# A change to a kernel

A Trainium2 kernel in raw Bass. Each change is traced through the code before it is run; then its result is given, and at the end why.

## The kernel

This version passes the check below. Parts that the changes do not touch are left out, as marked.

~~~python
from contextlib import ExitStack
import numpy as np
import concourse.bass as bass
from concourse import mybir
FP32 = mybir.dt.float32
BF16 = mybir.dt.bfloat16
INT32 = mybir.dt.int32
ALU = mybir.AluOpType
ACT = mybir.ActivationFunctionType
AX = mybir.AxisListType
P = 128
T = 256
D = 128
TT = T // P
H, DH = 16, 8
PAIRS = H // 2
BLK = P + T
E, HID = 8, 128
# ... lines 19 to 27 left out
K_ROWS = 96
VW = 32
CENTER = float(1.0 / np.e)
LOWER = float(0.5 - np.log(4.0 / 3.0))
UPPER = 0.5
ROUND = 1.5 * 2.0 ** 22
A1_SCALE = 16.0 / DH ** 0.5
# ... lines 35 to 40 stand in the diff
    def mark(self, ins):
        ins.then_inc(self.sem, 1)
        self.k += 1
    def wait(self):
        self.eng.wait_ge(self.sem, self.n * self.per_seq + self.k)
    def close(self):
        assert self.k == self.per_seq, (self.sem, self.k, self.per_seq)
def build(nc, B, x, wq0, wk0, wv0, bq0, bk0, bv0, wo0, bo0, wg, wu, wd, wr, temp,
          wq1, wk1, wv1, wo1, slopes, power, fg, fu, fd, out):
    ctx = ExitStack()
    with ctx:
# ... lines 52 to 57 left out
        WQ = {"a0": sb("wq0_sb", [P, D]), "a1": sb("wq1_sb", [P, D])}
        WK = {"a0": sb("wk0_sb", [P, D]), "a1": sb("wk1_sb", [P, D])}
        WV = {"a0": sb("wv0_sb", [P, D]), "a1": sb("wv1_sb", [P, D])}
        WO = {"a0": sb("wo0_sb", [P, D]), "a1": sb("wo1_sb", [P, D])}
# ... lines 62 to 65 left out
        Wg = sb("Wg", [P, E, HID])
        Wu = sb("Wu", [P, E, HID])
        Wd = sb("Wd", [P, E, D])
        Wr = sb("Wr", [P, E])
        tempb = sb("tempb", [P, 1])
        ntinv = sb("ntinv", [P, 1])
# ... lines 72 to 79 left out
        tri = sb("tri", [P, E, E])
# ... lines 81 to 86 left out
        work = sb("work", [P, (RING0 + RING1 + RRING) * PAIR_COLS + 2 * E * T])
# ... lines 88 to 98 left out
        xT = [sb(f"xT{i}", [P, T]) for i in range(4)]
# ... lines 100 to 122 left out
        eneg = sb("eneg", [P, TT, E])
        inh = sb("inh", [P, TT, E])
        dist = sb("dist", [P, TT, E])
        zone = sb("zone", [P, TT, E])
        wexp = sb("wexp", [P, TT, E])
        fbx = sb("fbx", [P, TT, E])
        wsum = sb("wsum", [P, TT])
        noex = sb("noex", [P, TT])
        cgt = sb("cgt", [P, TT, E, E])
        ceq = sb("ceq", [P, TT, E, E])
        cnt = sb("cnt", [P, TT, E])
        wts = sb("wts", [P, TT, E])
        experts_work = work[:, len(pair) * PAIR_COLS:].rearrange("p (s c) -> p s c", s=2)
        sg = experts_work[:, 0].rearrange("p (e t) -> p e t", e=E)
        hg = experts_work[:, 1].rearrange("p (e t) -> p e t", e=E)
# ... lines 138 to 146 left out
        SC = [ps("sc0", [P, 2, 512]), ps("sc1", [P, 2, 512])]
        OT = ps("ot", [P, 2, 512])
        MA = ps("mm_a", [P, 512])
        MB = ps("mm_b", [P, 512])
        MM = {"a0": MA, "a1": MB}
# ... lines 152 to 160 left out
        x_ready = [None, sem("x_a0_ready"), sem("x_f0_ready"), sem("x_a1_ready")]
# ... lines 162 to 165 left out
        xT_ready = [sem(f"xT{i}_ready") for i in range(4)]
        at = {}
        for a in ("a0", "a1"):
            for s in ("qk_made", "qk_copied", "parts_ready", "v_made", "v_ready", "rows_landed", "split_step", "scored", "p_exp",
                      "p_ready", "p_used", "ot_copied", "ot_turned", "on_ready", "on_turned", "onT_ready",
                      "projected", "dve_step"):
                at[a, s] = sem(f"{a}_{s}")
# ... lines 173 to 186 left out
        s_eneg = sem("f0_eneg_ready")
        s_dist = sem("f0_dist_ready")
        s_wexp = sem("f0_wexp_ready")
        s_gate = sem("f0_gate_made")
        s_silu = sem("f0_silu_ready")
# ... lines 192 to 200 left out
        f1_copied = sem("f1_gate_up_copied")
        f1_silu = sem("f1_silu_ready")
        f1_hm = sem("f1_h_product_ready")
        f1_hq = sem("f1_hq_ready")
        f1_hturned = sem("f1_h_turned")
        f1_hT = sem("f1_hT_ready")
        f1_down = sem("f1_down_made")
        f1_y = sem("f1_y_ready")
# ... lines 209 to 213 left out
        def active(n):
            return not isinstance(n, int) or 0 <= n < B
        def count(n, per=1, k=None):
            k = per if k is None else k
            return max(0, min(n * per + k, B * per)) if isinstance(n, int) else n * per + k
        def run_bodies(eng, body):
            first, last = min(LAG + 1, B - LEAD), B - LEAD
            for i in range(-LEAD, first):
                body(i)
            if first < last:
                with eng.Fori(first, last) as i:
                    body(i)
            for i in range(max(first, last), B + LAG):
# ... lines 227 to 230 left out
        loads = [(WQ["a0"], wq0), (WK["a0"], wk0), (WV["a0"], wv0), (WO["a0"], wo0), (bq, bq0), (bk, bk0),
                 (bv, bv0.partition_broadcast(P)), (bo, bo0.partition_broadcast(P)), (Wg, wg), (Wu, wu), (Wd, wd),
                 (Wr, wr), (tempb, temp.partition_broadcast(P)), (pw, power.partition_broadcast(P)),
# ... lines 234 to 236 left out
        def _(sp):
# ... lines 238 to 260 left out
            def stack(a, n):
                sp.wait_ge(at[a, "parts_ready"], count(n))
                settle(sp)
                sp.wait_ge(at[a, "scored"], count(n - 1, PAIRS))
                settle(sp)
                for t, (i, j) in enumerate(TERMS):
                    r = t * DH
                    sp.dma_start(QS[a][r:r + DH], qkp[a][:, i, 0:T]).then_inc(at[a, "rows_landed"], 16)
                    sp.dma_start(KS[a][r:r + DH], qkp[a][:, j, T:2 * T]).then_inc(at[a, "rows_landed"], 16)
                if a == "a0":
                    sp.dma_start(QS[a][QK_ROWS:QK_ROWS + 3], QS["a1"][K_ROWS - 3:K_ROWS]).then_inc(at[a, "rows_landed"], 16)
            def stack_max(n):
                sp.wait_ge(s_mT, count(n))
                settle(sp)
                sp.dma_start(QS["a0"][QK_ROWS:QK_ROWS + 3], mT[:]).then_inc(s_m_landed, 16)
            def store(n):
                sp.wait_ge(f1_y, count(n))
# ... lines 278 to 293 stand in the diff
        def _(pe):
            mm, turn = nc.tensor.matmul, nc.tensor.transpose
            pe.wait_ge(const_ready, 1)
            k = 0
            pe.wait_ge(setup_dve, 2)
            for g in range(2):
                turns = [turn(MM[("a0", "a1")[g]][:, c * FP:(c + 1) * FP], fgu[:, g, c, :], ident[0:FP, 0:FP])
                         for c in range(4)]
                turns[-1].then_inc(setup_T, 1)
            for c, w in enumerate(FC):
                last = turn(OT[0:w, 0, c * P:(c + 1) * P], fdn[:, c * P:c * P + w], ident[:])
            last.then_inc(setup_T, 1)
# ... lines 306 to 308 left out
            def turn_x(i, n, bank):
                pe.wait_ge(xh_ready[i], count(n))
                for t in range(TT):
                    last = turn(bank[:, t * P:(t + 1) * P], xh[i][:, t, :], ident[:])
                last.then_inc(xh_turned[i], 1)
            def make_qk(a, n):
                i = 0 if a == "a0" else 2
                bank = MM[a]
                pe.wait_ge(xT_ready[i], count(n))
                mm(bank[:, 0:P], WQ[a][:], xT[i][:, P:T], start=True, stop=True)
                mm(bank[:, P:T], WQ[a][:], xT[i][:, 0:P], start=True, stop=True)
                mm(bank[:, T:2 * T], WK[a][:], xT[i][:], start=True, stop=True).then_inc(at[a, "qk_made"], 1)
            def make_v(a, n):
                i = 0 if a == "a0" else 2
                pe.wait_ge(at[a, "qk_copied"], count(n, 2))
                if a == "a0":
                    pe.wait_ge(x_ready[1], count(n - 1))
                for t in range(TT):
                    last = mm(MM[a][:, t * D:(t + 1) * D], xT[i][:, t * P:(t + 1) * P], WV[a][:], start=True, stop=True)
                last.then_inc(at[a, "v_made"], 1)
            def max_scores(n, h):
                q, k, o = QS["a0"], KS["a0"], MA
# ... lines 331 to 337 stand in the diff
                mm(diag, identb[:], causal[:, None, :].to_broadcast([P, 2, P]), start=True, stop=False,
                   skip_group_check=True)
                mm(o[:, 0:P], q[:, h, P:T], k[:, h, 0:P], start=False, stop=False, skip_group_check=True)
                last = mm(o[:, P:BLK], q[:, h, 0:P], k[:, h, :], start=False, stop=True, skip_group_check=True)
                last.then_inc(s_max_scored, 1)
            def turn_max(n):
                pe.wait_ge(s_mparts, count(n))
                settle(pe)
                bank = MA[0:3 * H, 0:P].bitcast(BF16)
                for t in range(TT):
                    last = turn(bank[:, t * P:(t + 1) * P], mparts[:, t].rearrange("p c h -> p (c h)"), identb[:])
                last.then_inc(s_m_turned, 1)
            def scores(a, n, p, slot):
                q, k = QS[a], KS[a]
                for j in range(2):
                    h, o = 2 * p + j, SC[slot][:, j]
                    mm(o[:, 0:T], k[:, h, 0:P], q[:, h, :], start=True, stop=True)
                    last = mm(o[:, T:BLK], k[:, h, P:T], q[:, h, 0:P], start=True, stop=True)
                last.then_inc(at[a, "scored"], 1)
            def scores0(n, p):
                if p == 0:
                    pe.wait_ge(s_m_landed, 16 * count(n))
                    pe.wait_ge(s_silu, count(n - 1, 2))
                else:
                    pe.wait_ge(at["a0", "p_exp"], count(n, PAIRS, p))
                scores("a0", n, p, 1)
            def scores1(n, p):
                if p == 0:
                    pe.wait_ge(at["a1", "rows_landed"], 16 * count(n, 12))
                    pe.wait_ge(x_ready[2], count(n + 1, 2))
                elif p == 1:
                    pe.wait_ge(at["a0", "p_exp"], count(n + 2, PAIRS))
                else:
                    pe.wait_ge(s_g, count(n, PAIRS, p - 1))
                scores("a1", n, p, p % 2)
            def values(a, n, p):
                if p == 0:
                    pe.wait_ge(at[a, "v_ready"], count(n))
                    pe.wait_ge(at[("a1", "on_ready") if a == "a0" else ("a0", "on_ready")], count(n - 3 if a == "a0" else n + 2))
                pe.wait_ge(at[a, "p_ready"], count(n, PAIRS, p + 1))
                pt = PT[a][p % len(PT[a])]
                for t in range(TT):
                    for j in range(2):
# ... lines 381 to 384 left out
                        last = mm(o[:, 0:cols], V[a][:, t, h, :], src, start=t == 0, stop=t == 1,
                                  tile_position=(0, c))
                last.then_inc(at[a, "p_used"], 1)
            def turn_out(a, n):
                pe.wait_ge(at[a, "ot_copied"], count(n))
                for t in range(TT):
# ... lines 391 to 406 stand in the diff
                last.then_inc(at[a, "projected"], 1)
# ... lines 408 to 414 stand in the diff
                for e in range(4 * half, 4 * half + 4):
                    o = SC[half][:, (e // 2) % 2, (e % 2) * T:(e % 2 + 1) * T]
                    last = mm(o, Wg[:, e, :], xT[1][:], start=True, stop=True)
                last.then_inc(s_gate, 1)
            def ups(n, u):
                if u < 2:
                    pe.wait_ge(s_silu, count(n, 2, 1))
                else:
                    pe.wait_ge(s_h, count(n, 4, u - 1))
                for e in (2 * u, 2 * u + 1):
                    last = mm(SC[0][:, u % 2, (e % 2) * T:(e % 2 + 1) * T], Wu[:, e, :], xT[1][:], start=True, stop=True)
                last.then_inc(s_up, 1)
            def downs(n, u):
                t, half = u // 2, u % 2
# ... lines 429 to 432 left out
                for e in range(4 * half, 4 * half + 4):
                    last = mm(SC[0][:, half, (e % 4) * D:(e % 4 + 1) * D], hg[:, e, t * P:(t + 1) * P], Wd[:, e, :],
                              start=True, stop=True)
                last.then_inc(s_down, 1)
            def f1_gate_up(n, k):
                t, g = k // 2, k % 2
                if k == 0:
                    pe.wait_ge(xT_ready[3], count(n))
                else:
                    pe.wait_ge(f1_copied, count(n, 4, k))
                mm(MB[:, 0:FH], xT[3][:, t * P:(t + 1) * P], WguT[:, g, :], start=True, stop=True).then_inc(f1_up, 1)
# ... lines 444 to 450 stand in the diff
                    last = turn(MB[0:w, c * P:(c + 1) * P], hq[:, t, c * P:c * P + w], ident[:])
                last.then_inc(f1_hturned, 1)
            def f1_project(n):
                pe.wait_ge(f1_hT, count(n, 2))
                for t in range(TT):
                    for c, w in enumerate(FC):
                        last = mm(MB[:, t * D:(t + 1) * D], hqT[0:w, t, c, :], WdT[0:w, c, :], start=(c == 0),
# ... lines 458 to 524 stand in the diff
            A = nc.scalar.activation
            nc.scalar.preload_act_table_set("natural_log_exp_and_others")
            act.wait_ge(w_loaded, 16 * N_LOADS)
            def copy_xT(i, n, bank):
                act.wait_ge(xh_turned[i], count(n))
                nc.scalar.copy(xT[i][:], bank[:, 0:T]).then_inc(xT_ready[i], 1)
            def copy_qk(a, n):
                act.wait_ge(at[a, "qk_made"], count(n))
                for j, b in enumerate((bq, bk)):
                    dst, src = qk32[a][:, j * T:(j + 1) * T], MM[a][:, j * T:(j + 1) * T]
                    if a == "a0":
                        ins = A(dst, src, ACT.Identity, bias=b[:])
                    else:
                        ins = A(dst, src, ACT.Identity, scale=A1_SCALE if j == 0 else 1.0)
                    ins.then_inc(at[a, "qk_copied"], 1)
            def copy_max(n):
                act.wait_ge(s_m_turned, count(n))
                nc.scalar.copy(mT[:], MA[0:3 * H, 0:P].bitcast(BF16)).then_inc(s_mT, 1)
            def exp_pair(n, p):
                act.wait_ge(at["a0", "scored"], count(n, PAIRS, p + 1))
                act.wait_ge(at["a0", "p_used"], count(n, PAIRS, p + 1 - RING0))
                A(PT["a0"][p % RING0][:], SC[1][:, :, 0:BLK], ACT.Exp, scale=DH ** -0.5).then_inc(at["a0", "p_exp"], 1)
            def a1_pair(n, p):
                r = rcp[p % RRING][:]
                act.wait_ge(at["a1", "scored"], count(n, PAIRS, p + 1))
                act.wait_ge(s_g, count(n, PAIRS, p + 1 - RRING))
                A(r, SC[p % 2][:, :, 0:BLK], ACT.Abs, bias=mhalf[:, 0:1]).then_inc(s_abs, 1)
                act.wait_ge(s_abs, count(n, PAIRS, p + 1))
                A(r, r, ACT.Ln, bias=1.0).then_inc(s_log, 1)
                act.wait_ge(s_log, count(n, PAIRS, p + 1))
                A(r, r, ACT.Exp, scale=-1.0).then_inc(s_rcp, 1)
            def copy_out(a, n):
                act.wait_ge(at[a, "p_used"], count(n, PAIRS))
                nc.scalar.copy(ots[a][:].rearrange("p (b c) -> p b c", b=2), OT[:]).then_inc(at[a, "ot_copied"], 1)
            def copy_onT(a, n):
                act.wait_ge(at[a, "on_turned"], count(n))
# ... lines 561 to 571 stand in the diff
                dst = (fgr, fur)[k % 2]
                nc.scalar.copy(dst[:, k // 2, :], MB[:, 0:FH]).then_inc(f1_copied, 1)
            def f1_copy_hT(n, t):
                act.wait_ge(f1_hturned, count(n, 2, t + 1))
# ... lines 576 to 630 stand in the diff
            V_ = nc.vector
            def quant(st, src, dst, cols, rows_=P, done=None):
                nb = cols // QB
                blk = lambda z: z.rearrange("p (b k) -> p b k", k=QB)
                wide = lambda z: z[0:rows_, 0:nb][:, :, None].to_broadcast([rows_, nb, QB])
                v, m = qv[:].rearrange("p t f -> p (t f)")[0:rows_, 0:cols], qm[:].rearrange("p t f -> p (t f)")[0:rows_, 0:cols]
# ... lines 637 to 663 left out
                last = V_.tensor_tensor(blk(dst), blk(v), wide(qsc), ALU.mult)
                if done is None:
                    st.mark(last)
                else:
                    last.then_inc(done, 1)
            def run(steps):
                for _ in steps:
                    pass
# ... lines 672 to 682 left out
            st.mark(V_.reciprocal(ntinv[:], tempb[:]))
            st.wait()
            st.mark(V_.tensor_scalar(ntinv[:], ntinv[:], -1.0, None, ALU.mult))
# ... lines 686 to 706 left out
            for g in range(2):
                w = fgu[:, g].rearrange("p c k -> p (c k)")
                run(quant(st, w, w, 4 * D, FP))
                st.wait()
            run(quant(st, fdn[:], fdn[:], FH))
# ... lines 712 to 714 left out
            for g in range(2):
                st.mark(V_.tensor_copy(WguT[:, g, :], MM[("a0", "a1")[g]][:, 0:FH]))
# ... lines 717 to 720 left out
            def norm(i, n):
                if i == 0:
                    dve.wait_ge(x_loaded, 16 * count(n))
                else:
                    dve.wait_ge(x_ready[i], count(n, 2 if i == 2 else 1))
                st = Steps(dve, ln_step[i], 2, n)
                for t in range(TT):
                    st.mark(V_.bn_stats(stats[i][:, t, :], X[i][:, t, :]))
                st.wait()
                settle(dve)
                V_.bn_aggr(mv[i][:, 0, :], stats[i][:, 0, :])
                V_.bn_aggr(mv[i][:, 1, :], stats[i][:, 1, :]).then_inc(mv_ready[i], 1)
                st.close()
            def split(a, n):
# ... lines 735 to 748 left out
            def copy_v(a, n):
                dve.wait_ge(at[a, "v_made"], count(n))
                dve.wait_ge(at[a, "p_used"], count(n - 1, PAIRS))
                src = MM[a][:, 0:TT * D].rearrange("p (t h d) -> p t h d", t=TT, d=DH)
                dst = V[a][:, :, :, 0:DH]
                if a == "a0":
                    bias = bv[:].rearrange("p (h d) -> p h d", d=DH)
                    for t in range(TT):
                        ins = V_.tensor_tensor(dst[:, t], src[:, t], bias, ALU.add)
                else:
                    for t in range(TT):
                        ins = V_.tensor_copy(dst[:, t], src[:, t])
                ins.then_inc(at[a, "v_ready"], 1)
            def read_max(n, h):
                dve.wait_ge(s_max_scored, count(n, H, h + 1))
                V_.tensor_reduce(mx3[:, h, :], MA[:, 0:BLK].rearrange("p (b k) -> p b k", k=P), AX.X,
                                 ALU.max).then_inc(s_max_read, 1)
# ... lines 766 to 780 left out
            def g_pair(n, p):
                dve.wait_ge(s_rcp, count(n, PAIRS, p + 1))
                dve.wait_ge(at["a1", "p_used"], count(n, PAIRS, p + 1 - RING1))
                V_.scalar_tensor_tensor(PT["a1"][p % RING1][:], SC[p % 2][:, :, 0:BLK], 0.5, rcp[p % RRING][:],
                                        ALU.max, ALU.mult).then_inc(s_g, 1)
            def normalise(a, n):
# ... lines 787 to 801 left out
            def residual(a, n):
                dve.wait_ge(at[a, "projected"], count(n))
                src = MM[a][:, 0:TT * D].rearrange("p (t d) -> p t d", d=D)
                if a == "a0":
                    dve.wait_ge(xb_ready, count(n))
                    dve.wait_ge(x_ready[2], count(n - 1, 2))
                    V_.tensor_tensor(X[1][:], src, xb[:], ALU.add).then_inc(x_ready[1], 1)
                else:
                    dve.wait_ge(x3_copied, count(n - 1))
                    V_.tensor_tensor(X[3][:], src, x2_kept[:], ALU.add).then_inc(x_ready[3], 1)
            F0 = 16 + 8
            def route_dist(n):
                st = Steps(dve, f0_step, F0, n)
                dve.wait_ge(s_eneg, count(n))
                st.mark(V_.tensor_scalar(inh[:], eneg[:], 1.0, None, ALU.add))
# ... lines 817 to 825 left out
            def route_weights(n, st):
                dve.wait_ge(s_dist, count(n))
                for t in range(TT):
                    de = dist[:, t, :, None].to_broadcast([P, E, E])
                    dj = dist[:, t, None, :].to_broadcast([P, E, E])
# ... lines 831 to 848 left out
                st.mark(V_.tensor_tensor(fbx[:], fbx[:], noex[:, :, None].to_broadcast([P, TT, E]), ALU.mult))
# ... lines 850 to 857 left out
                st.wait()
                st.mark(V_.tensor_tensor(wts[:], wexp[:], wsum[:, :, None].to_broadcast([P, TT, E]), ALU.mult))
                st.close()
            def hidden(n, u):
                dve.wait_ge(s_up, count(n, 4, u + 1))
                dve.wait_ge(s_silu, count(n, 2, u // 2 + 1))
# ... lines 864 to 870 stand in the diff
                    dve.wait_ge(x2_copied, count(n - 1))
                    dve.wait_ge(f0_step, count(n, F0))
                for e in range(4 * half, 4 * half + 4):
                    if e > 0:
                        dve.wait_ge(acc_step, count(n, TT * (E - 1), t * (E - 1) + e))
                    ins = V_.scalar_tensor_tensor(X[2][:, t, :], SC[0][:, half, (e % 4) * D:(e % 4 + 1) * D],
                                                  wts[:, t, e:e + 1], X[1 if e == 0 else 2][:, t, :], ALU.mult, ALU.add)
                    if e < E - 1:
# ... lines 879 to 884 stand in the diff
                    dve.wait_ge(x_ready[2], count(n, 2, t + 1))
                dve.sem_inc(s_comb, 1)
            FX, FQ = 9, 9
            def f1_quant_x(n):
                dve.wait_ge(xn3_ready, count(n))
                st = Steps(dve, fx_step, FX, n)
                w = xh[3][:].rearrange("p t d -> p (t d)")
                yield from quant(st, w, w, TT * D, done=xh_ready[3])
                st.close()
            def f1_quant_h(n):
                dve.wait_ge(f1_hm, count(n))
                st = Steps(dve, fq_step, FQ, n)
                w = hq[:].rearrange("p t f -> p (t f)")
                yield from quant(st, w, w, TT * FH, done=f1_hq)
                st.close()
            def f1_residual(n):
                dve.wait_ge(f1_down, count(n))
                dve.wait_ge(stored, 16 * count(n - 1))
                dve.wait_ge(x3_copied, count(n))
# ... lines 904 to 956 stand in the diff
            G = nc.gpsimd
            step = sem("setup_gpsimd")
            for k, ins in enumerate([
                G.memset(ident[:], 0.0), G.memset(causal[:], 0.0), G.memset(tri[:], 1.0), G.memset(mhalf[:], -0.5),
                G.memset(ones3[:], 1.0), G.iota(posi[:], [[1, T]], base=0, channel_multiplier=0),
                G.memset(QS["a0"][:], 0.0), G.memset(KS["a0"][:], 0.0), G.memset(QS["a1"][:], 0.0),
# ... lines 963 to 969 left out
            G.affine_select(out=tri[:], in_=tri[:], compare_op=ALU.is_gt, fill=0.0, base=0,
                            pattern=[[1, E], [-1, E]], channel_multiplier=0).then_inc(step, 1)
# ... lines 972 to 975 left out
            def apply_norm(i, n):
                pool.wait_ge(mv_ready[i], count(n))
                settle(pool)
                G.tensor_scalar(veps[i][:], mv[i][:, :, 1], 1.0, LN_EPS, ALU.mult, ALU.add).then_inc(pool_step[i], 1)
                pool.wait_ge(pool_step[i], count(n))
                G.tensor_tensor(rstd[i][:], veps[i][:], mhalf[:], ALU.pow).then_inc(rstd_ready[i], 1)
                pool.wait_ge(rstd_ready[i], count(n))
                pool.wait_ge(xh_turned[i], count(n - 1))
                settle(pool)
                for t in range(TT):
                    ins = G.tensor_scalar(xh[i][:, t, :], X[i][:, t, :], mv[i][:, t, 0:1], rstd[i][:, t:t + 1],
                                          ALU.subtract, ALU.mult)
                ins.then_inc(xn3_ready if i == 3 else xh_ready[i], 1)
            def add_bias(n):
                pool.wait_ge(x_loaded, 16 * count(n))
                pool.wait_ge(x_ready[1], count(n - 1))
                G.tensor_tensor(xb[:], X[0][:], bo[:, None, :].to_broadcast([P, TT, D]), ALU.add).then_inc(xb_ready, 1)
# ... lines 993 to 998 left out
            def mask_exp(n, p):
                pool.wait_ge(at["a0", "p_exp"], count(n, PAIRS, p + 1))
                mask(PT["a0"][p % RING0][:], zero).then_inc(at["a0", "p_ready"], 1)
            def prob_pair(n, p, square):
                pool.wait_ge(s_g, count(n, PAIRS, p + 1))
                z = PT["a1"][p % RING1]
                mask(z[:], g_masked).then_inc(s_gm, 1)
                pool.wait_ge(s_gm, count(n, PAIRS, p + 1))
# ... lines 1007 to 1011 left out
            def keep_x2(n):
                pool.wait_ge(x_ready[2], count(n, 2))
                pool.wait_ge(x_ready[3], count(n - 1))
                settle(pool)
                G.tensor_copy(x2_kept[:], X[2][:]).then_inc(x2_copied, 1)
            def keep_x3(n):
                pool.wait_ge(x_ready[3], count(n))
                pool.wait_ge(f1_y, count(n - 1))
                settle(pool)
                G.tensor_copy(x3_kept[:], X[3][:]).then_inc(x3_copied, 1)
            def f1_product(n):
                pool.wait_ge(f1_silu, count(n))
# ... lines 1024 to 1052 stand in the diff
            with pool.Else():
                run_bodies(pool, lambda i: body(i, False))
def kernel(L0_attn_x, L0_attn_W_qkv, L0_attn_b_qkv, L0_attn_W_proj, L0_attn_b_proj, L0_ffn_Wg, L0_ffn_Wu,
           L0_ffn_Wd, L0_ffn_Wr, L0_ffn_temperature, L1_attn_Wq, L1_attn_Wk, L1_attn_Wv, L1_attn_Wo,
           L1_attn_alibi_slopes, L1_attn_power, L1_ffn_w_gate, L1_ffn_w_up, L1_ffn_w_down):
    import concourse.bacc as bacc
    from concourse.bass_utils import run_bass_kernel_spmd
# ... lines 1060 to 1087 left out
~~~

## The check

Each version is built for the chip and then run in the instruction-level simulator with its race detector on. The run must end, and the outputs must be finite and agree with the reference within bounds. A version can fail by a data race, a semaphore race, a deadlock, NaN or inf, wrong values, a read of memory that it has not written, or a refusal by the build. The simulator fills memory that was never written with NaN and refuses most reads of bytes that still belong to an earlier tile. The race detector takes semaphore waits and drains, with what follows from them, as order. Queue order serves between TensorE's matmuls and transposes, except in the row-tile case below; on another engine it does not order a compute instruction's write after an earlier compute instruction's read, whatever the distance. It also counts as data races, when nothing orders them, two engines on one PSUM bank and 32-partition quadrant, reads included; two matmuls from different row tiles of one tiling mode into one bank and quadrant; and two Pool instructions in which different Q7 cores both read or both write the same 16 partitions, the cores being counted from each operand's start partition. A wait on an engine's compute instruction covers its earlier compute instructions. Most reads of SBUF or PSUM bytes last written under another tensor's name are refused, padding included.

## Change 1, to the kernel above

~~~diff
--- before.py
+++ after.py
@@ -35,6 +35,7 @@
 G_MASKED = float((np.float32(-10000.0) / np.float32(10001.0) + np.float32(1.0)) * np.float32(0.5))
 LEAD, LAG = 2, 4
 RING0, RING1, RRING = 4, 3, 2
+HEADS_AT = (0, 0, 3, 3, 3, 2, 3, 2)
 class Steps:
     def __init__(self, eng, sem, per_seq, n):
         self.eng, self.sem, self.per_seq, self.n, self.k = eng, sem, per_seq, n, 0
@@ -278,16 +279,17 @@
                 settle(sp)
                 sp.dma_start(out[n].rearrange("(t p) d -> p t d", p=P), y[:]).then_inc(stored, 16)
             def body(i):
-                if active(i - 2):
-                    stack("a1", i - 2)
-                if active(i + 1):
-                    stack("a0", i + 1)
+                nx, a0, f0, a1, t1, f1 = i + 1, i, i - 1, i - 2, i - 3, i - 4
+                if active(a1):
+                    stack("a1", a1)
+                if active(nx):
+                    stack("a0", nx)
                 if active(i + 2) and not (isinstance(i, int) and i + 2 == 0):
                     load_x(i + 2)
-                if active(i - 4):
-                    store(i - 4)
-                if active(i + 1):
-                    stack_max(i + 1)
+                if active(nx):
+                    stack_max(nx)
+                if active(f1):
+                    store(f1)
             run_bodies(sp, body)
             sp.wait_ge(stored, 16 * B)
         @block.tensor
@@ -331,7 +333,6 @@
                 if h == 0:
                     pe.wait_ge(at["a0", "rows_landed"], 16 * count(n, 13))
                     pe.wait_ge(at["a0", "v_ready"], count(n))
-                    pe.wait_ge(s_eneg, count(n - 1))
                 else:
                     pe.wait_ge(s_max_read, count(n, H, h))
                 diag = o[:, 0:2 * T].rearrange("p (b k) -> p b k", k=T)[:, :, 0:P]
@@ -391,16 +392,18 @@
                     for g in range(4):
                         last = turn(OT[:, t, g * P:(g + 1) * P], ots[a][:, g * T + (1 - t) * P:g * T + (2 - t) * P], ident[:])
                 last.then_inc(at[a, "ot_turned"], 1)
-            def project(a, n):
+            def turn_normalised(a, n):
                 bank = MM[a]
                 pe.wait_ge(at[a, "on_ready"], count(n))
                 if a == "a0":
                     pe.wait_ge(at["a0", "qk_copied"], count(n + 1, 2))
                 else:
-                    pe.wait_ge(f1_y, count(n - 2))
+                    pe.wait_ge(at["a1", "v_ready"], count(n + 1))
                 for t in range(TT):
                     last = turn(bank[:, t * P:(t + 1) * P], on[a][:, t, :], ident[:])
                 last.then_inc(at[a, "on_turned"], 1)
+            def project(a, n):
+                bank = MM[a]
                 pe.wait_ge(at[a, "onT_ready"], count(n))
                 for t in range(TT):
                     last = mm(bank[:, t * D:(t + 1) * D], onT[a][:, t * P:(t + 1) * P], WO[a][:], start=True, stop=True)
@@ -408,7 +411,7 @@
             def route(n):
                 pe.wait_ge(xT_ready[1], count(n))
                 for t in range(TT):
-                    last = mm(MA[:, t * E:(t + 1) * E], xT[1][:, t * P:(t + 1) * P], Wr[:], start=True, stop=True)
+                    last = mm(MB[:, t * E:(t + 1) * E], xT[1][:, t * P:(t + 1) * P], Wr[:], start=True, stop=True)
                 last.then_inc(s_routed, 1)
             def gates(n, half):
                 pe.wait_ge(s_g, count(n - 2, PAIRS, PAIRS - 1 + half))
@@ -444,7 +447,7 @@
             def f1_turn(n, t):
                 if t == 0:
                     pe.wait_ge(f1_hq, count(n))
-                    pe.wait_ge(f1_copied, count(n + 1, 4))
+                    pe.wait_ge(s_eneg, count(n + 4))
                 else:
                     pe.wait_ge(f1_hT, count(n, 2, 1))
                 for c, w in enumerate(FC):
@@ -458,67 +461,81 @@
                                   stop=(c == 2))
                 last.then_inc(f1_down, 1)
             def body(i):
-                nx, a0, f0, a1, f1, f1b = i + 1, i, i - 1, i - 2, i - 3, i - 4
+                nx, a0, f0, a1, t1, f1 = i + 1, i, i - 1, i - 2, i - 3, i - 4
                 if active(a1):
-                    pe.wait_ge(x_ready[3], count(a1 - 1))
+                    pe.wait_ge(f1_y, count(f1 - 1))
                     turn_x(2, a1, MB)
                 if active(nx):
                     pe.wait_ge(s_mT, count(nx - 1))
                     turn_x(0, nx, MA)
                 if active(f0):
                     gates(f0, 0)
-                    gates(f0, 1)
                 if active(a1):
                     make_qk("a1", a1)
+                if active(t1):
+                    values("a1", t1, PAIRS - 2)
+                if active(f0):
+                    gates(f0, 1)
                 if active(nx):
                     make_qk("a0", nx)
+                if active(t1):
+                    values("a1", t1, PAIRS - 1)
                 for p in range(PAIRS + 2):
                     if active(a0) and p < PAIRS:
                         scores0(a0, p)
-                    if p == 1 and active(a1):
+                    if active(a1) and p == 0:
                         make_v("a1", a1)
                     if active(f0) and p < 8:
                         ups(f0, p) if p < 4 else downs(f0, p - 4)
-                    if active(f1):
-                        if p == 2:
-                            pe.wait_ge(at["a1", "v_ready"], count(f1 + 1))
-                            turn_x(3, f1, MB)
-                        if 3 <= p < 7:
-                            f1_gate_up(f1, p - 3)
+                    if active(t1):
+                        if p == 0:
+                            turn_out("a1", t1)
+                        if p == 1:
+                            turn_normalised("a1", t1)
+                        if p == 3:
+                            project("a1", t1)
                     if active(a0) and p >= 2:
                         values("a0", a0, p - 2)
+                if active(a1):
+                    scores1(a1, 0)
                 if active(a0):
                     turn_out("a0", a0)
                 if active(a1):
-                    scores1(a1, 0)
-                if active(a0):
-                    project("a0", a0)
-                if active(a1):
                     scores1(a1, 1)
-                if active(nx):
-                    make_v("a0", nx)
-                if active(a0):
-                    pe.wait_ge(at["a0", "v_ready"], count(a0 + 1))
-                    turn_x(1, a0, MA)
-                    route(a0)
+                head = 0
                 for p in range(PAIRS):
-                    if active(nx):
-                        max_scores(nx, 2 * p)
                     if active(a1) and p + 2 < PAIRS:
                         scores1(a1, p + 2)
-                    if active(nx):
-                        max_scores(nx, 2 * p + 1)
                     if active(a1) and p >= 2:
                         values("a1", a1, p - 2)
-                    if active(f1b) and p >= 5:
-                        f1_turn(f1b, p - 5) if p < 7 else f1_project(f1b)
+                    if active(a0):
+                        if p == 0:
+                            turn_normalised("a0", a0)
+                        if p == 1:
+                            project("a0", a0)
+                    if active(nx) and p == 2:
+                        make_v("a0", nx)
+                    if active(t1):
+                        if p == 0:
+                            pe.wait_ge(x_ready[3], count(t1))
+                            turn_x(3, t1, MB)
+                        if p in (1, 2):
+                            f1_gate_up(t1, 2 * p - 2)
+                            f1_gate_up(t1, 2 * p - 1)
+                    if active(a0):
+                        if p == 3:
+                            pe.wait_ge(f1_copied, count(t1, 4))
+                            turn_x(1, a0, MB)
+                        if p == 4:
+                            route(a0)
+                    if active(nx):
+                        for _ in range(HEADS_AT[p]):
+                            max_scores(nx, head)
+                            head += 1
+                    if active(f1) and p >= 5:
+                        f1_turn(f1, p - 5) if p < 7 else f1_project(f1)
                 if active(nx):
                     turn_max(nx)
-                if active(a1):
-                    for p in range(PAIRS - 2, PAIRS):
-                        values("a1", a1, p)
-                    turn_out("a1", a1)
-                    project("a1", a1)
             run_bodies(pe, body)
         @block.scalar
         def _(act):
@@ -561,11 +578,15 @@
                 nc.scalar.copy(onT[a][:], MM[a][:, 0:T]).then_inc(at[a, "onT_ready"], 1)
             def route_exp(n):
                 act.wait_ge(s_routed, count(n))
-                A(eneg[:].rearrange("p t e -> p (t e)"), MA[:, 0:TT * E], ACT.Exp, scale=ntinv[:]).then_inc(s_eneg, 1)
+                A(eneg[:].rearrange("p t e -> p (t e)"), MB[:, 0:TT * E], ACT.Exp, scale=ntinv[:]).then_inc(s_eneg, 1)
             def route_weights(n):
                 act.wait_ge(s_dist, count(n))
                 A(wexp[:], dist[:], ACT.Exp, scale=-10.0)
                 A(fbx[:], dist[:], ACT.Exp, scale=-1.0 / 0.3).then_inc(s_wexp, 1)
+            def silu_gates(n, half):
+                act.wait_ge(s_gate, count(n, 2, half + 1))
+                A(sg[:, 4 * half:4 * half + 4, :].rearrange("p (b e) t -> p b (e t)", b=2), SC[half][:],
+                  ACT.Silu).then_inc(s_silu, 1)
             def f1_copy(n, k):
                 act.wait_ge(f1_up, count(n, 4, k + 1))
                 act.wait_ge(f1_hm, count(n - 1))
@@ -576,55 +597,54 @@
                 nc.scalar.copy(hqT[:, t, 0:2, :], MB[:, 0:2 * P].rearrange("p (c k) -> p c k", k=P))
                 nc.scalar.copy(hqT[0:FC[2], t, 2, :], MB[0:FC[2], 2 * P:3 * P]).then_inc(f1_hT, 1)
             def body(i):
-                nx, a0, f0, a1, f1, f1b = i + 1, i, i - 1, i - 2, i - 3, i - 4
+                nx, a0, f0, a1, t1, f1 = i + 1, i, i - 1, i - 2, i - 3, i - 4
                 if active(a1):
                     copy_xT(2, a1, MB)
                 if active(nx):
                     copy_xT(0, nx, MA)
-                if active(f1b):
-                    act.wait_ge(f1_copied, count(f1b, 4))
+                if active(f1):
+                    act.wait_ge(f1_copied, count(f1, 4))
                     A(fgr[:], fgr[:], ACT.Silu).then_inc(f1_silu, 1)
                 if active(f0):
-                    for half in range(2):
-                        act.wait_ge(s_gate, count(f0, 2, half + 1))
-                        A(sg[:, 4 * half:4 * half + 4, :].rearrange("p (b e) t -> p b (e t)", b=2), SC[half][:],
-                          ACT.Silu).then_inc(s_silu, 1)
-                nc.scalar.preload_act_table_set("natural_log_exp_and_others")
+                    silu_gates(f0, 0)
                 if active(a1):
                     copy_qk("a1", a1)
+                if active(f0):
+                    silu_gates(f0, 1)
+                nc.scalar.preload_act_table_set("natural_log_exp_and_others")
                 if active(nx):
                     copy_qk("a0", nx)
+                if active(t1):
+                    copy_out("a1", t1)
                 for p in range(PAIRS):
                     if active(a0):
                         exp_pair(a0, p)
-                    if active(f1):
-                        if p == 2:
-                            copy_xT(3, f1, MB)
-                        if 3 <= p < 7:
-                            f1_copy(f1, p - 3)
+                    if active(t1) and p == 2:
+                        copy_onT("a1", t1)
                 if active(a0):
                     copy_out("a0", a0)
-                if active(a1):
-                    a1_pair(a1, 0)
-                if active(a0):
-                    copy_onT("a0", a0)
-                if active(a1):
-                    a1_pair(a1, 1)
-                if active(a0):
-                    copy_xT(1, a0, MA)
-                    route_exp(a0)
-                for p in range(2, PAIRS):
+                for p in range(PAIRS):
                     if active(a1):
                         a1_pair(a1, p)
-                    if active(a0) and p == 3:
-                        route_weights(a0)
-                    if active(f1b) and p >= 6:
-                        f1_copy_hT(f1b, p - 6)
+                    if active(a0) and p == 0:
+                        copy_onT("a0", a0)
+                    if active(t1):
+                        if p == 0:
+                            copy_xT(3, t1, MB)
+                        if p in (1, 2):
+                            f1_copy(t1, 2 * p - 2)
+                            f1_copy(t1, 2 * p - 1)
+                    if active(a0):
+                        if p == 3:
+                            copy_xT(1, a0, MB)
+                        if p == 4:
+                            route_exp(a0)
+                        if p == 6:
+                            route_weights(a0)
+                    if active(f1) and p in (5, 6):
+                        f1_copy_hT(f1, p - 5)
                 if active(nx):
                     copy_max(nx)
-                if active(a1):
-                    copy_out("a1", a1)
-                    copy_onT("a1", a1)
             run_bodies(act, body)
         @block.vector
         def _(dve):
@@ -864,7 +884,7 @@
                 view = lambda z: z[:, 2 * u:2 * u + 2, :].rearrange("p e t -> p (e t)")
                 V_.tensor_tensor(view(hg), SC[0][:, u % 2], view(sg), ALU.mult).then_inc(s_h, 1)
             acc_step = sem("f0_acc_step")
-            def combine(n, u):
+            def combine(n, u, between):
                 t, half = u // 2, u % 2
                 dve.wait_ge(s_down, count(n, 4, u + 1))
                 if u == 0:
@@ -879,6 +899,7 @@
                         ins.then_inc(acc_step, 1)
                     else:
                         ins.then_inc(x_ready[2], 1)
+                    next(between, None)
                 if half == 0:
                     dve.wait_ge(acc_step, count(n, TT * (E - 1), t * (E - 1) + 4))
                 else:
@@ -904,53 +925,62 @@
                 src = MB[:, 0:TT * D].rearrange("p (t d) -> p t d", d=D)
                 V_.tensor_tensor(y[:], src, x3_kept[:], ALU.add).then_inc(f1_y, 1)
             def body(i):
-                nx, a0, f0, a1, f1, f1b = i + 1, i, i - 1, i - 2, i - 3, i - 4
-                if active(f1):
-                    norm(3, f1)
-                    run(f1_quant_x(f1))
+                nx, a0, f0, a1, t1, f1 = i + 1, i, i - 1, i - 2, i - 3, i - 4
+                none = iter(())
+                split0 = split("a0", nx) if active(nx) else none
+                quant_x = f1_quant_x(t1) if active(t1) else none
+                quant_h = f1_quant_h(f1) if active(f1) else none
                 if active(a1):
                     run(split("a1", a1))
-                sp0 = split("a0", nx) if active(nx) else iter(())
+                    copy_v("a1", a1)
                 for u in range(4):
                     if active(f0):
                         hidden(f0, u)
-                    next(sp0, None)
-                    if u == 1 and active(a1):
-                        copy_v("a1", a1)
-                run(sp0)
+                    if u == 0 and active(t1):
+                        normalise("a1", t1)
+                    next(split0, None)
+                if active(t1):
+                    residual("a1", t1)
+                    norm(3, t1)
+                run(split0)
                 if active(f0):
                     for u in range(4):
-                        combine(f0, u)
+                        combine(f0, u, quant_x if u > 0 else none)
+                run(quant_x)
                 if active(a0):
                     normalise("a0", a0)
-                    residual("a0", a0)
-                    norm(1, a0)
-                if active(nx):
-                    copy_v("a0", nx)
-                qh = f1_quant_h(f1b) if active(f1b) else iter(())
+                head = 0
                 for p in range(PAIRS):
                     if active(a1):
                         g_pair(a1, p)
+                    if active(a0) and p == 1:
+                        residual("a0", a0)
+                        norm(1, a0)
+                    if active(nx) and p == 2:
+                        copy_v("a0", nx)
+                    if active(f0) and p == 0:
+                        norm(2, f0)
+                    if active(i + 2) and p == 6:
+                        norm(0, i + 2)
+                    next(quant_h, None)
+                    for _ in range(HEADS_AT[p]):
+                        if active(nx):
+                            read_max(nx, head)
+                            head += 1
+                        next(quant_h, None)
+                    if p < 2:
+                        next(quant_h, None)
+                    if p == 5:
+                        run(quant_h)
                     if active(a0):
-                        if p == 0:
+                        if p == 5:
                             st = route_dist(a0)
-                        if p == 3:
+                        if p == 7:
                             route_weights(a0, st)
-                    for j in range(2):
-                        if active(nx):
-                            read_max(nx, 2 * p + j)
-                        next(qh, None)
                 if active(nx):
                     max_parts(nx)
-                if active(f1b):
-                    f1_residual(f1b)
-                if active(i + 2):
-                    norm(0, i + 2)
-                if active(f0):
-                    norm(2, f0)
-                if active(a1):
-                    normalise("a1", a1)
-                    residual("a1", a1)
+                if active(f1):
+                    f1_residual(f1)
             run_bodies(dve, body)
         @block.gpsimd
         def _(pool):
@@ -1024,29 +1054,29 @@
                 pool.wait_ge(f1_hturned, count(n - 1, 2))
                 G.tensor_tensor(hq[:], fgr[:], fur[:], ALU.mult).then_inc(f1_hm, 1)
             def body(i, square):
-                nx, a0, f0, a1, f1, f1b = i + 1, i, i - 1, i - 2, i - 3, i - 4
+                nx, a0, f0, a1, t1, f1 = i + 1, i, i - 1, i - 2, i - 3, i - 4
                 if active(f1):
-                    apply_norm(3, f1)
-                if active(a1):
-                    keep_x2(a1)
-                if active(f1b):
-                    f1_product(f1b)
-                if active(a0):
-                    for p in range(PAIRS):
+                    f1_product(f1)
+                for p in range(PAIRS):
+                    if active(a0):
                         mask_exp(a0, p)
-                if active(a0):
-                    apply_norm(1, a0)
-                if active(nx):
-                    add_bias(nx)
+                    if active(a1) and p == 1:
+                        keep_x2(a1)
+                    if active(t1) and p == 2:
+                        apply_norm(3, t1)
                 for p in range(PAIRS):
                     if active(a1):
                         prob_pair(a1, p, square)
-                if active(f1):
-                    keep_x3(f1)
-                if active(i + 2):
-                    apply_norm(0, i + 2)
-                if active(f0):
-                    apply_norm(2, f0)
+                    if active(a0) and p == 1:
+                        apply_norm(1, a0)
+                    if active(nx) and p == 1:
+                        add_bias(nx)
+                    if active(f0) and p == 3:
+                        apply_norm(2, f0)
+                    if active(i + 2) and p == 6:
+                        apply_norm(0, i + 2)
+                if active(t1):
+                    keep_x3(t1)
             exponent = pool.value_load(pw[0:1, 0:1].bitcast(INT32))
             with pool.If(exponent == 0x40000000):
                 run_bodies(pool, lambda i: body(i, True))
~~~

### Trace

Step 1. Hunks in order.
- `HEADS_AT = (0, 0, 3, 3, 3, 2, 3, 2)` is new; its sum is 16 = H.
- SP: `stack_max` goes before `store`.
- `max_scores` drops its wait on `s_eneg`.
- `project` is split; `turn_normalised` for a1 waits on `at["a1","v_ready"]` count(n+1) instead of `f1_y`.
- `route` and `route_exp` move from MA to MB.
- `f1_turn` t==0 swaps `f1_copied` count(n+1, 4) for `s_eneg` count(n+4).
- PE body: the last two a1 `values`, `turn_out`, `turn_normalised` and `project` move to stage t1 = i-3; `turn_x(1)` uses MB.
- ACT body follows, with `silu_gates`; DVE `combine` takes `between`, and norms and residuals move; Pool interleaves norms and `keep_x2`.

Step 2. Can SP lock up? `stack_max(nx)` waits on `s_mT`, from `copy_max` at the end of ACT's body. `f1_residual(f1)` waits for `stored` count(f1-1), issued one body earlier. Neither needs this body's `store`, so the swap is harmless.

Step 3. First half of a middle body, i=6 (nx=7, a0=6, f0=5, a1=4, t1=3, f1=2). PE p=0 issues `scores0`, `make_v`, `ups(0)` and `turn_out`. ACT issues `copy_out("a1", 3)` after `copy_qk("a0", 7)`, made earlier on PE. DVE runs `hidden(5,0)` and then `normalise("a1", 3)`; `ups(0)` is ahead of `turn_out`, so both are fed. At p=3 `project("a1", 3)` needs `copy_onT`, after `exp_pair(6,2)`, which has its scores.
Pool: `keep_x2(4)` sits after `mask_exp(6,1)` and waits on `x_ready[3]` count(3), which means `residual("a1", 3)`. PE reaches that `project` having needed only mask 0; `values(6,1)` comes after it. No cycle forms.

Step 4. Is x2_kept safe? `residual("a1", 3)` reads x2_kept for 3; body 5's `combine(4)` waited on `x2_copied` count(3) on the same DVE. The overwrite by `keep_x2(4)` waits on `x_ready[3]` count(3). `combine(5)` waits on `x2_copied` count(4), whose Pool wait the earlier DVE residual meets. Closed both ways.

Step 5. OT bank: `values("a0", 6, 0)` waits on a1 `on_ready` count(3), so `normalise` has read OT. `values("a1", 4, 0)` waits on a0 `on_ready` count(6). SC: `gates(5,0)` waits on s_g seven of item 3, pair 6 being the last in SC[0]; `gates(5,1)` waits on all eight. Both are sound.

Step 6. Second half of body 6. PE p=1 `project("a0")` follows `scores1(4,3)`, which needs two s_g; DVE does `g_pair` 1 before `residual("a0")`. At p=2 `make_v` needs `x_ready[1]`, given at DVE p=1. At p=3 `turn_x(1)` needs Pool's `apply_norm(1)`, after `prob_pair` 1. At p=4 `route` feeds ACT's p=4 `route_exp`, and DVE's `route_dist` is at p=5. Heads per p match on PE and DVE, each `max_scores` after head 0 waiting on the previous `s_max_read`. `run(quant_h)` at DVE p=5 precedes the PE need in `f1_turn` at p=5 and depends on nothing later. No deadlock.

Step 7. MB chain in the middle body: turn_x(2), `xT_ready[2]`, make_qk, `qk_copied`, make_v, `v_ready`, turn_normalised, `onT_ready`, project, `x_ready[3]`, turn_x(3), `xT_ready[3]`, gate_up 0..3, `f1_copied`, turn_x(1), `xT_ready[1]`, route, `s_eneg` count(f1+4)=count(a0), f1_turn, `f1_hT`, f1_project, `f1_y`, next turn_x(2). Every handover has a wait while all stages are active.

Step 8. First trips: in body 2 `turn_x(2, 0, MB)` waits on f1_y count(-3), which is 0. Could `route_exp(1)` from body 1 still read MB? With nx active, PE's `turn_max(2)` in body 1 waited on `s_mparts`, and DVE's `max_parts` comes after `route_dist(1)`, which waited on `s_eneg`. That orders it. B is not printed; this covers B of at least 5, and a smaller B could add trouble.

Step 9. Last trips. The wait that protects the fourth gate/up copy is now `pe.wait_ge(f1_copied, count(t1, 4))`, inside `if active(a0)` at p==3. In `f1_turn` the old wait is gone. What guards `f1_turn` when a0 is inactive?
Body B: a0=B is inactive, a1=B-2 active, t1=B-3, f1=B-4. `s_eneg` count(B) clamps to B, already met by body B-1. PE at p=5 first runs `scores1(a1, 7)`, waiting on `s_g` six; that needs `s_rcp` six from ACT, issued after `f1_copy(t1, 3)` of ACT p=2. An accidental order holds. Body B+1 has a1=B-1 and is covered likewise.

Step 10. Body B+2, which runs because LAG is 4: nx, a0, f0 and a1 (=B) are inactive; t1=B-1 and f1=B-2 are active.
PE: the p=2 line `f1_gate_up(t1, 2 * p - 1)` is k=3; it waits on `f1_copied` 4(B-1)+3 and writes MB[:, 0:FH]. At p=3 there is no turn_x(1) and hence no `f1_copied` wait. There are no scores1, values or max_scores. At p=5 `f1_turn(B-2, 0)` waits on `f1_hq` count(B-2)=B-1 and on `s_eneg` count(B+2), clamped to B and long met. Then it writes MB[0:w, c*P:...].
ACT: `f1_copy(B-1, 3)` reads MB[:, 0:FH], the same bank and bytes.
Does `f1_hq` carry that read? `f1_quant_h(B-2)` waits on `f1_hm(B-2)`; Pool's `f1_product` waits on `f1_silu(B-2)`, issued on ACT at the top of the body, before any of its f1_copy calls. Earlier DVE work (`residual("a1", B-1)`, norm 3, `quant_x`) precedes even the gate/up matmuls. Nothing on that path waits for `f1_copied` 4B. The removed line gave exactly count(B-1, 4) = 4B.
So the PE write and the ACT read of MB have no order. The Trainium skill's PSUM page makes TensorE write against ScalarE access on one bank and quadrant a collision whatever the columns.

Step 11. The remaining end: body B+3 has t1=B inactive and f1=B-1. `f1_turn` follows body B+2's `f1_project(B-2)`, whose reader is `f1_residual`. DVE then runs `quant_h(B-1)` in body B+3 after that residual, so `f1_hq` count(B-1) covers it. The gate/up copies are covered because `f1_silu(B-1)` is later on ACT. Fine.

Step 12. Weighing. The steady loop looks free of deadlock, and its banks are handed over properly. The clamped `s_eneg` wait leaves body B+2 with `f1_turn` writing MB unordered against the last `f1_copy`. That holds for every B and every schedule, since no wait edge exists. Lines left out (split, quant, downs) hold no visible reason for that edge. The forecast is a data race in MB during the drain.

Verdict before the run: it fails with a data race (chance of passing: 5 in 100).

### Result

The version failed with a data race.

~~~text
PsumBankConflict: PSUM bank conflict (core 0): Activation READ(mm_b) and the earlier PE WRITE(mm_b) both use PSUM bank 7, partitions 0-31, and nothing orders them: the earlier instruction is PE instruction #8630 and engine Activation is only synchronized with PE instructions through #8627.
Prior Instruction I-3542 :  PE Matmult out=[dt.float32@mm_b_set+256:[[512, 96], [1, 128]]] in=[dt.float32@ident_set:[[128, 128], [1, 128]], dt.float32@hq_set+256:[[704, 128], [1, 96]]] start_tensor_calc=True stop_tensor_calc=True is_transpose=True tile_size=(128, 128) tile_position=(0, 0)  update:S[f1_h_turned]++1
Current Instruction I-4729 : ACT TensorCopy wait:S[f1_h_product_ready]>=31 out=[dt.float32@fur_set+352:[[704, 128], [1, 352]]] in=[dt.float32@mm_b_set:[[512, 128], [1, 352]]]  update:S[f1_gate_up_copied]++1
~~~

## Trying a fix

Step 10 found it: `mm_b` is MB, `fur_set+352` is `f1_copy(31, 3)`, and PE #8630 is the last transpose of `f1_turn(30, 0)`. Its `f1_copied` wait must return beside `s_eneg`; placed there, it holds without `a0`.

~~~diff
--- before.py
+++ after.py
@@ -448,4 +448,5 @@
                 if t == 0:
                     pe.wait_ge(f1_hq, count(n))
+                    pe.wait_ge(f1_copied, count(n + 1, 4))
                     pe.wait_ge(s_eneg, count(n + 4))
                 else:
~~~

In body B+2 the added wait asks for 4B copies, the last being the conflicting read. ACT issues that copy at p=2, needing only gate/up work already issued on PE, so no cycle forms. In full bodies the wait at p=3 already covers it, and in body B+3 the count clamps to 4B. The run had reached item 31, so another race or deadlock would likely be in the last drain bodies; their remaining MB handovers go through DVE order. Chance of passing: 92 in 100.

The patched version passed the check.

The pass confirms that the restored wait cures the fault, in the simulator; the patched version was not run on a chip. It gives up only the freedom of `f1_turn` to run ahead of the last copy. The forecast's "remaining MB handovers go through DVE order" is false: `turn_x(3, ...)` to `f1_gate_up` passes through ACT's `xT_ready[3]`, the gate/up matmuls through `f1_copied`, and `f1_turn` to `f1_project` through ACT's `f1_hT`. Its "needing only gate/up work already issued on PE" is false too: `f1_copy` also waits on `f1_hm` count(n-1), Pool's product for item B-2. The `f1_hq` wait before the added one needs that same product, so there is still no cycle. Moving the body's `f1_copied` wait from `if active(a0)` to `if active(t1)` would also order the two; that was not run.

## Why change 1 failed

The deciding rule is on the Trainium skill's PSUM page: two engines on one bank and quadrant at once collide. In the passing kernel `pe.wait_ge(f1_copied, count(n + 1, 4))` in `f1_turn` kept them apart with no need of an active a0. The `s_eneg` wait does so only while `route_exp(a0)` follows the copies on ACT. On a chip an overlap would raise an error or corrupt the copy; the timing there is not run.

The trace in hindsight. Step 10 decided it. One overstatement is in step 12: "That holds for every B". At B = 1, body B+2 has f1 = -1, which is inactive, so no such turn exists; it needs B of at least 2. Step 10's "There are no scores1, values or max_scores" is true only of the two loops over p: `values("a1", t1, ...)` still runs twice at the top of body B+2, before the gate/up matmuls, so it gives no order here. Step 9 names only the `f1_copied` wait as the protection and misses that `s_eneg` itself covers the copies while a0 is active. The failing run confirms that `f1_hq` does not carry the ACT read.

To carry over. When a direct wait is replaced by one on another stage's semaphore in a software pipeline, trace the fill and drain bodies: where that stage is inactive and its count clamps, check that the old order still follows from some wait.
